# A change to a kernel

A Trainium2 kernel in raw Bass. Each change is traced through the code before it is run; then its result is given, and at the end why.

## The inputs

From the reference program:

~~~python
kernel_name = 'mk_seq_postln_d1_jaxref_r4_d7c0d8'
~~~

The reference program's inputs, by name, type and shape:

~~~text
L0_attn_x: float32 [2, 4096, 256]
L0_attn_time_maa_x: float32 [1, 1, 256]
L0_attn_time_maa_w: float32 [1, 1, 256]
L0_attn_time_maa_k: float32 [1, 1, 256]
L0_attn_time_maa_v: float32 [1, 1, 256]
L0_attn_time_maa_r: float32 [1, 1, 256]
L0_attn_time_maa_w1: float32 [256, 128]
L0_attn_time_maa_w2: float32 [4, 32, 256]
L0_attn_time_decay: float32 [1, 1, 256]
L0_attn_time_decay_w1: float32 [256, 64]
L0_attn_time_decay_w2: float32 [64, 256]
L0_attn_time_faaaa: float32 [16, 16]
L0_attn_W_r: float32 [256, 256]
L0_attn_W_k: float32 [256, 256]
L0_attn_W_v: float32 [256, 256]
L0_attn_W_o: float32 [256, 256]
L0_attn_ln_g: float32 [256]
L0_attn_ln_b: float32 [256]
L0_ffn_gate_w: float32 [256, 32]
L0_ffn_gate_b: float32 [32]
L0_ffn_w1: float32 [32, 256, 1024]
L0_ffn_b1: float32 [32, 1024]
L0_ffn_w2: float32 [32, 1024, 256]
L0_ffn_b2: float32 [32, 256]
~~~

## The kernel

This version passes the check below. Parts that the changes do not touch are left out, as marked.

~~~python
from contextlib import ExitStack
import concourse.bass as bass
from concourse import mybir
F32 = mybir.dt.float32
BF16 = mybir.dt.bfloat16
F32R = mybir.dt.float32r
U32 = mybir.dt.uint32
ALU = mybir.AluOpType
ACT = mybir.ActivationFunctionType
AX = mybir.AxisListType
P = 128
BATCH = 2
LN_EPS = 1e-5
ROW_AT, WEIGHTS_AT, EXPERTS_AT, FIELDS = 0, 1, 3, 5
def stage_value(index, per_stage, within):
    return index * per_stage + within
def wait_from(eng, sem, value):
    if not isinstance(value, int) or value > 0:
        eng.wait_ge(sem, value)
def rwkv_moe(nc, x, maa_x, maa_w, maa_k, maa_v, maa_r, maa_w1, maa_w2, decay, decay_w1, decay_w2,
             faaaa, W_r, W_k, W_v, W_o, ln_g, ln_b, gate_w, gate_b, w1, b1, w2, b2, out):
    B, T, C = x.shape
    E = gate_w.shape[1]
    NTOK = B * T
    NSLOT = E * expert_slots(NTOK, E)
# ... lines 26 to 28 left out
    sums = nc.dram_tensor("sums", (spare_rows(NTOK, E) + NTOK, C), F32, kind="Internal").ap()
    xe_dram = nc.dram_tensor("expert_in_rows", (NSLOT, C + FIELDS), F32, kind="Internal").ap()
    whole = ExitStack()
    with whole:
        def keep_sb(name, shape, dt):
            return whole.enter_context(nc.sbuf_tensor(name, shape, dt))
        ident = keep_sb("ident", [P, P], F32)
# ... lines 36 to 49 left out
        last_norm(nc, sums, out_rows)
# ... lines 51 to 54 left out
def time_mix(nc, x_rows, sums, xe_dram, maa_x, maa_w, maa_k, maa_v, maa_r, maa_w1, maa_w2, decay,
             decay_w1, decay_w2, faaaa, W_r, W_k, W_v, W_o, ln_g, ln_b, gate_w, gate_b, ident,
             first_loads):
    NTOK, C = x_rows.shape
    H, HS = faaaa.shape
    MIX, DMIX, _ = maa_w2.shape
    DDEC = decay_w1.shape[1]
    E = gate_w.shape[1]
    NH = C // P
    HPH = P // HS
    TC = 512
    NCHUNK = NTOK // TC
    CPB = NCHUNK // BATCH
    TPC = TC // P
    NU = NH * HS
    QUAD = 4
    NQ = NU // QUAD
    QH = NQ // NH
    NPAIR = NU // 2
    LAG = 4
# ... lines 75 to 80 stand in the diff
    SKIP = 1 << 20
    assert NCHUNK % 2 == 0 and MIX * DMIX == P and NSLOT < SKIP
    with ExitStack() as ctx:
        def sb(name, shape, dt=F32):
            return ctx.enter_context(nc.sbuf_tensor(name, shape, dt))
        def psum(name, shape):
            return ctx.enter_context(nc.psum_tensor(name, shape, F32))
        def sem(name):
            return ctx.enter_context(nc.semaphore(name))
        mu_x = sb("mu_x", [P, NH])
# ... lines 91 to 93 left out
        g_col = sb("g_col", [P, NH])
        b_col = sb("b_col", [P, NH])
        eps_col = sb("eps_col", [P, 1])
# ... lines 97 to 104 left out
        wo_sb = sb("wo_sb", [P, NH, C])
        gate_sb = sb("gate_sb", [P, NH, E])
        gate_bias = sb("gate_bias", [P, E])
# ... lines 108 to 111 left out
        before = sb("before", [P, P], BF16)
        ones = sb("ones", [P, P], BF16)
        expert_id = sb("expert_id", [P, E])
# ... lines 115 to 131 left out
        S = sb("S", [P, RING, QUAD, TC + 1])
        carry = sb("carry", [P, NQ, QUAD])
        prod = sb("prod", [P, 2, QUAD, TC])
        y_sum = sb("y_sum", [P, NH, TC])
        yT = sb("yT", [P, NH, TC])
        y_tok = sb("y_tok", [P, TPC, C])
        x_res = sb("x_res", [P, TPC, C])
        x1_row = sb("x1_row", [P, TPC, C + FIELDS])
        stats = sb("stats", [P, TPC, 6])
        mv = sb("mv", [P, TPC, 2])
# ... lines 142 to 144 left out
        rstd = sb("rstd", [P, 2, TPC])
        offset = sb("offset", [P, 2, TPC])
        minus_mean = sb("minus_mean", [P, 2, TPC])
        logits = sb("logits", [P, TPC, E])
        top = sb("top", [P, TPC, 8])
        top_i = sb("top_i", [P, TPC, 8], U32)
        onehot = sb("onehot", [P, 2, TPC, E])
        hits = sb("hits", [P, TPC, E], BF16)
        seen = sb("seen", [P, E], BF16)
        scratch = sb("scratch", [P, 2, TPC, E])
        pos = sb("pos", [P, 2, TPC])
        fresh = sb("fresh", [P, E])
        sum_row = sb("sum_row", [P, TPC])
        slot_f = sb("slot_f", [P, TPC, 2])
        past = sb("past", [P, 2, TPC])
        put_slot = sb("put_slot", [P, TPC, 2], U32)
        gap = sb("gap", [P, TPC])
        ratio = sb("ratio", [P, TPC])
        half_col = sb("half_col", [P, 1])
        vb = psum("vb", [P, 2, 2, TC])
        ypsum = psum("ypsum", [P, TC])
        pa = psum("pa", [P, 2, TC])
        pc = psum("pc", [P, TC])
# ... lines 168 to 175 left out
        seen_set = sem("seen_set")
# ... lines 177 to 206 left out
        y_full = sem("y_full")
        y_summed = sem("y_summed")
        c_full = sem("c_full")
        c_drained = sem("c_drained")
        res_loaded = sem("res_loaded")
        x1_stored = sem("x1_stored")
        s_dve = sem("s_dve")
        squared = sem("squared")
        root_done = sem("root_done")
# ... lines 216 to 221 stand in the diff
        x1 = x1_row[:, :, 0:C]
        row_experts = x1_row[:, :, C + EXPERTS_AT:C + EXPERTS_AT + 2]
        row_weights = x1_row[:, :, C + WEIGHTS_AT:C + WEIGHTS_AT + 2]
        pick_raw = xm[:, 2].rearrange("p h t -> p (h t)").rearrange("p (j m) -> p j m", m=P)
        zeros = y_tok[:].rearrange("p q c -> p (q c)")
        w2_raw = x1[:, 0, :]
        wo_raw = xm[:, 1]
        def per_chan(v):
            return v.rearrange("(h p) -> p h", p=P)
# ... lines 231 to 268 left out
        XM_OF = {"w": 0, "k": 1, "v": 2, "r": 0}
# ... lines 270 to 278 left out
        NPLACE = 6
# ... lines 280 to 285 left out
        def wait_drained(eng, i, name):
            wait_from(eng, drained_sem(name), stage_value(i, NAB, FA[name] // 2 + 1))
        block = ctx.enter_context(nc.Block())
        @block.sync
        def _(sp):
            sp.dma_start(x_tok[:], x_rows[0:TC, :].rearrange("(q p) c -> p q c", p=P)).then_inc(x_loaded, 16)
            for to, of in loads[0::2]:
                sp.dma_start(to, of, allow_slow_non_contiguous=True).then_inc(s_w, 16)
# ... lines 294 to 301 left out
            def chunk_io(i, par, do_a, do_c, more_x=True):
                if do_c:
                    wait_from(sp, c_drained, stage_value(i - 1, NCF, 0) if isinstance(i, int)
                              else stage_value(i, NCF, -NCF))
                    sp.dma_start(x_res[:], x_rows[bass.ds(i * TC - TC, TC), :].rearrange("(q p) c -> p q c", p=P)
                                 ).then_inc(res_loaded, 16)
                if do_a:
                    if more_x:
                        sp.wait_ge(a_full, stage_value(i + 1, NA, NH))
                        sp.dma_start(x_tok[:], x_rows[bass.ds(i * TC + 2 * TC, TC), :]
                                     .rearrange("(q p) c -> p q c", p=P)).then_inc(x_loaded, 16)
                    stack_v(i + 1, 1 - par)
                if do_c:
                    store_x1(i - 1)
            def store_x1(c):
                sp.wait_ge(normed, stage_value(c, 2 * TPC, 2 * TPC))
                sp.dma_start(sums[bass.ds(SPARE + c * TC, TC), :].rearrange("(q p) c -> p q c", p=P), x1
                             ).then_inc(x1_stored, 16)
# ... lines 320 to 322 left out
            chunk_io(0, 0, True, False)
            chunk_io(1, 1, True, True)
            chunk_io(2, 0, True, True)
            with sp.Fori(1, NCHUNK // 2 - 2) as n:
                chunk_io(2 * n + 1, 1, True, True)
                chunk_io(2 * n + 2, 0, True, True)
            chunk_io(NCHUNK - 3, 1, True, True)
            chunk_io(NCHUNK - 2, 0, True, True, False)
            first_loads(sp)
            chunk_io(NCHUNK - 1, 1, False, True)
# ... lines 333 to 341 stand in the diff
            body(1, 1, True, True)
            body(2, 0, True, True)
            with eng.Fori(1, NCHUNK // 2 - 1) as n:
# ... lines 345 to 352 stand in the diff
            pe.wait_ge(s_w, 16 * len(loads))
            for half, bank in enumerate((pa[:, 0, :], pc)):
                pe.matmul(bank[:, 0:C + 2], to_jh[:], wo_raw[:, half, 0:C + 2], start=True, stop=True
                          ).then_inc(wo_ordered, 1)
            pe.wait_ge(wo_kept, 3 * NH)
            pe.wait_ge(wv_ordered, 1)
            pe.wait_ge(w1_set, NH + 1)
            pe.wait_ge(own_set, NH)
            pe.wait_ge(w2_set, 2 * MIX + 1)
# ... lines 362 to 364 left out
            def stage_a(i, par, s):
                if s == AT["x0"]:
                    pe.wait_ge(x_loaded, stage_value(i, 16, 16))
                for h in range(NH):
                    if s == AT[f"x{h}"]:
                        a_fill(i, f"x{h}")
                        for q in range(TPC):
                            last = pe.transpose(pa_of(f"x{h}")[:, q * P:(q + 1) * P], x_tok[:, q, h * P:(h + 1) * P],
                                                ident[:])
                        last.then_inc(a_full, 1)
                if s == AT["hid"]:
                    a_fill(i, "hid")
                    wait_drained(pe, i, "x1")
# ... lines 378 to 381 left out
                    for h in range(NH):
                        last = pe.matmul(pa_of("hid"), w1_before[:, h, :], xT[:, h, 0:TC], start=False,
                                         stop=h == NH - 1)
                    last.then_inc(a_full, 1)
                for f, n in enumerate(MIXES):
                    for h in range(NH):
                        if s == AT[f"m{n}{h}"]:
                            a_fill(i, f"m{n}{h}")
                            for k, (wp, hp) in enumerate(((0, 0), (1, 0), (0, 1))):
# ... lines 391 to 394 left out
                                last = pe.matmul(pa_of(f"m{n}{h}"), w2_sb[:, wp, f, h * P:(h + 1) * P],
                                                 hid_parts[:, hp, :], start=k == 0, stop=k == 2)
                            last.then_inc(a_full, 1)
                if s == AT["dw"]:
                    a_fill(i, "dw")
                    pe.wait_ge(mixed, stage_value(i, MIX * NH, NH))
                    for h in range(NH):
                        last = pe.matmul(pa_of("dw")[0:DDEC, :], dw1_sb[:, h, :], xm[:, XM_OF["w"], h, :],
                                         start=h == 0, stop=h == NH - 1)
                    last.then_inc(a_full, 1)
                for n, w_sb, order in (("K", wk_sb, 1), ("V", wv_sb, 2), ("R", wr_sb, 3)):
                    for h in range(NH):
                        if s == AT[f"{n}{h}"]:
                            a_fill(i, f"{n}{h}")
                            pe.wait_ge(mixed, stage_value(i, MIX * NH, (order + 1) * NH))
                            for g in range(NH):
                                last = pe.matmul(pa_of(f"{n}{h}"), w_sb[:, g, h * P:(h + 1) * P],
# ... lines 412 to 423 left out
            def c_fill(i, k):
                wait_from(pe, c_drained, stage_value(i, NCF, k))
            def stage_c(i, par, s):
                for k in range(2):
# ... lines 428 to 435 left out
                    if s == C_AT["back"] + k:
                        c_fill(i, 2 + k)
                        pe.wait_ge(normed, stage_value(i, 2 * TPC, TPC))
                        for h in range(NH):
                            for t in range(2):
                                last = pe.transpose(pc[:, h * 2 * P + t * P:h * 2 * P + (t + 1) * P],
                                                    y_tok[:, 2 * k + t, h * P:(h + 1) * P], ident[:])
                        last.then_inc(c_full, 1)
                    if s == C_AT[f"wo{k}"]:
                        c_fill(i, 4 + k)
                        for t in range(2):
                            for h in range(NH):
                                at = (2 * k + t) * P
                                last = pe.matmul(pc[:, t * C:(t + 1) * C], yT[:, h, at:at + P],
                                                 wo_sb[:, h, :], start=h == 0, stop=h == NH - 1)
                        last.then_inc(c_full, 1)
                    if s == C_AT["x1T"] + k:
                        c_fill(i, 6 + k)
                        pe.wait_ge(normed, stage_value(i, 2 * TPC, 2 * TPC))
                        for h in range(NH):
                            for t in range(2):
                                last = pe.transpose(pc[:, h * 2 * P + t * P:h * 2 * P + (t + 1) * P],
                                                    x1[:, 2 * k + t, h * P:(h + 1) * P], ident[:])
                        last.then_inc(c_full, 1)
                if s == C_AT["gate"]:
                    c_fill(i, 8)
                    for t in range(TPC):
                        for h in range(NH):
                            last = pe.matmul(pc[:, t * E:(t + 1) * E], yT[:, h, t * P:(t + 1) * P],
                                             gate_sb[:, h, :], start=h == 0, stop=h == NH - 1)
                    last.then_inc(c_full, 1)
                if s == C_AT["count"]:
                    c_fill(i, 9)
                    pe.wait_ge(s_dve, stage_value(i, NCH, HITS_AT))
                    wait_from(pe, seen_set, stage_value(i, 1, 0))
                    for t in range(TPC):
# ... lines 472 to 474 left out
                        last = pe.matmul(pc[:, t * E:(t + 1) * E], before[:], hits[:, t, :], start=False, stop=True)
                    last.then_inc(c_full, 1)
# ... lines 477 to 485 left out
            def reduce_y(i, par, q):
                half, jj = q // QH, q % QH
                pe.wait_ge(prod_done, stage_value(i, NQ, q + 1))
                if jj == 0:
                    wait_from(pe, y_summed, stage_value(i, NH, half))
                for g in range(QUAD):
                    last = pe.matmul(ypsum[32 * g:32 * g + 32, :], sum_y[:, jj, :], prod[:, q % 2, g, :],
                                     start=jj == 0, stop=False)
                last.then_inc(reduced, 1)
                if jj == QH - 1:
                    wait_drained(pe, i, f"B{half}")
                    pe.matmul(ypsum[:], ident[:], uT[:, par, half, :], start=False, stop=True).then_inc(y_full, 1)
            def body(i, par, do_a, do_c):
                for p in range(NPAIR):
# ... lines 500 to 502 left out
                        spread_v(i + 1, 1 - par, 0)
                    if do_a:
                        stage_a(i + 1, 1 - par, 2 * p)
                    if p in (LAG - 4, LAG - 2) and do_c:
                        reduce_y(i - 1, 1 - par, NQ + (p - LAG) // 2)
                    if p >= LAG and p % 2 == 0:
                        reduce_y(i, par, (p - LAG) // 2)
                    if do_c:
                        stage_c(i - 1, 1 - par, 2 * p)
                    if do_a:
# ... lines 513 to 523 stand in the diff
                    spread_v(i, par, 0)
            chunks(pe, body, first_a, last_c)
        @block.vector
        def _(dve):
            nc.vector.memset(zeros, 0.0).then_inc(s_zero, 1)
            nc.vector.memset(seen[:], 0.0).then_inc(s_const, 1)
            nc.vector.memset(carry[:], 0.0).then_inc(s_const, 1)
            nc.vector.memset(xT[:], 0.0).then_inc(s_const, 1)
            nc.vector.memset(eps_col[:], LN_EPS).then_inc(s_const, 1)
            nc.vector.memset(keep[:], 1.0).then_inc(s_const, 1)
            nc.vector.memset(half_col[:], 0.5).then_inc(s_const, 1)
            dve.wait_ge(s_const, N_CONST_POOL + 6)
            for b in range(NCHUNK // CPB):
                nc.vector.memset(keep[:, b * CPB:b * CPB + 1], 0.0).then_inc(s_const, 1)
            dve.wait_ge(s_w, 16 * len(loads))
            for g in range(NH):
                last = nc.vector.tensor_copy(
                    wv_sb[:, g, :].rearrange("p (a j h) -> p a j h", a=NH, j=HS),
                    xm[:, 0, g, 0:C].rearrange("p (a h j) -> p a j h", a=NH, j=HS))
            last.then_inc(wv_ordered, 1)
            dve.wait_ge(wo_ordered, NH)
            for half, bank in enumerate((pa[:, 0, :], pc)):
                nc.vector.tensor_copy(wo_sb[:, half, :], bank[:, 0:C]).then_inc(wo_kept, 1)
                nc.vector.tensor_copy(g_col[:, half:half + 1], bank[:, C:C + 1]).then_inc(wo_kept, 1)
                nc.vector.tensor_copy(b_col[:, half:half + 1], bank[:, C + 1:C + 2]).then_inc(wo_kept, 1)
# ... lines 549 to 551 left out
            for h in range(NH):
                nc.vector.tensor_scalar(sum_own[:, h, :], sum_head[:].rearrange("p j h -> p (j h)"),
                                        u_col[:, h:h + 1], None, ALU.mult).then_inc(own_set, 1)
# ... lines 555 to 558 left out
            nc.vector.tensor_tensor(w1_sb[:], w1_sb[:], w1_before[:], ALU.subtract).then_inc(w1_set, 1)
# ... lines 560 to 565 left out
            for f, rows in enumerate(blocks):
                nc.vector.tensor_tensor(w2_sb[rows, 1, f, :], w2_raw[rows], w2_sb[rows, 0, f, :].bitcast(F32),
                                        ALU.subtract).then_inc(w2_set, 1)
# ... lines 569 to 571 left out
            def stage_a(i, par, s):
# ... lines 573 to 610 left out
            def stage_c(i, par, s):
# ... lines 612 to 637 left out
                if s == C_AT["top"]:
                    dve.wait_ge(c_drained, stage_value(i, NCF, 9))
                    dve.sem_inc(wait_carrier, 1)
                    for t in range(TPC):
                        dve.max(top[:, t, :], logits[:, t, :]).then_inc(s_dve, 1)
                    chain(i, X1_AT + TPC)
                    dve.sem_inc(wait_carrier, 1)
                    for t in range(TPC):
                        dve.max_index(top_i[:, t, :], top[:, t, :], logits[:, t, :]).then_inc(s_dve, 1)
                    dve.tensor_tensor(gap[:], top[:, :, 1], top[:, :, 0], ALU.subtract).then_inc(s_dve, 1)
                    chain(i, GAP_AT)
                    dve.tensor_copy(row_experts, top_i[:, :, 0:2]).then_inc(s_dve, 1)
# ... lines 650 to 655 left out
                    dve.tensor_tensor(hits[:], onehot[:, 0], onehot[:, 1], ALU.add).then_inc(s_dve, 1)
                if s == C_AT["place"]:
                    dve.wait_ge(c_full, stage_value(i, NCF, 10))
                    for c in range(2):
                        dve.tensor_tensor(scratch[:, c], pc[:, 0:TPC * E].rearrange("p (t e) -> p t e", t=TPC),
                                          onehot[:, c], ALU.mult).then_inc(s_dve, 1)
                    wait_from(dve, seen_set, stage_value(i, 1, 0))
# ... lines 663 to 665 left out
                    wait_from(dve, placed, stage_value(i, NPLACE, 0))
                    dve.tensor_reduce(pos[:], scratch[:], AX.X, ALU.add).then_inc(c_drained, 1)
            def body(i, par, do_a, do_c):
                for p in range(NPAIR):
                    half = p // (NPAIR // NH)
                    q = p // 2
                    if do_a:
                        stage_a(i + 1, 1 - par, 2 * p)
# ... lines 674 to 676 left out
                    for g in range(2):
                        dve.wait_ge(vb_full, stage_value(i, NU, 2 * p + g + 1))
                        dve.tensor_tensor(vb[:, p % 2, g, :], vb[:, p % 2, g, :], kT[:, par, half, :], ALU.mult
                                          ).then_inc(kv_done, 1)
                    if p % 2 == 0:
                        dve.wait_ge(start_set, stage_value(i, NQ, q + 1))
                    for g in range(2):
                        line = S[:, q % RING, 2 * (p % 2) + g, :]
                        dve.wait_ge(kv_done, stage_value(i, NU, 2 * p + g + 1))
                        dve.tensor_tensor_scan(line[:, 1:TC + 1], wT[:, par, half, :], vb[:, p % 2, g, :],
                                               line[:, 0:1], ALU.mult, ALU.add).then_inc(scanned, 1)
                    if do_c:
                        stage_c(i - 1, 1 - par, 2 * p)
                    if do_a:
# ... lines 691 to 697 stand in the diff
                act.dma_start(to, of, allow_slow_non_contiguous=True).then_inc(s_w, 16)
            act.wait_ge(s_w, 16 * len(loads))
            act.wait_ge(wo_kept, 3 * NH)
            act.wait_ge(s_const, N_CONST)
            def drain(i, name):
                act.wait_ge(a_full, stage_value(i, NA, FA[name] + 1))
            def fill(k):
                if k == 0:
                    act.wait_ge(s_zero, 1)
                row = k * FILL
                if row < NSLOT:
                    n = min(FILL, NSLOT - row)
                    act.dma_start(xe_dram[row:row + n, :].rearrange("(p q) c -> p q c", q=FQ),
                                  zeros[0:n // FQ, None, 0:C + FIELDS].to_broadcast([n // FQ, FQ, C + FIELDS])
                                  ).then_inc(s_fill, 16)
                elif k == FILLS - 1:
                    act.dma_start(sums[0:SPARE, :].rearrange("(p q) c -> p q c", p=P),
                                  zeros[:, None, 0:C].to_broadcast([P, SPARE // P, C])).then_inc(s_fill, 16)
            def stage_a(i, par, s):
                if isinstance(i, int) and i == 0 and s in FILL_SLOTS:
                    fill(FILL_SLOTS.index(s))
                if isinstance(i, int) and i == 0 and s == SLOTS - 1:
                    set_start(0, 0, 0)
                if s == 0:
                    wait_from(act, mixed, stage_value(i, MIX * NH, 0))
                    wait_from(act, drained_sem("x1"), stage_value(i, NAB, FA["x1"] // 2 + 1 - NAB))
# ... lines 724 to 727 left out
                for h in range(NH):
                    if s == AT[f"x{h}"]:
                        drain(i, f"x{h}")
                        act.activation(xT[:, h, 1:TC + 1], pa_of(f"x{h}"), ACT.Copy).then_inc(drained_sem(f"x{h}"), 1)
                if s == AT["hid"]:
                    drain(i, "hid")
                    act.activation(pa_of("hid"), pa_of("hid"), ACT.Tanh).then_inc(hid_set, 1)
                    act.wait_ge(hid_set, stage_value(i, 1, 1))
                    act.activation(hid_parts[:, 0, :], pa_of("hid"), ACT.Copy).then_inc(hid_split, 1)
                for f, n in enumerate(MIXES):
                    for h in range(NH):
                        if s == AT[f"m{n}{h}"] and n not in DVE_MIXES:
# ... lines 740 to 742 left out
                            act.activation(xm[:, XM_OF[n], h, :], pa_of(f"m{n}{h}"), ACT.Identity,
                                           bias=mu[:, f, h:h + 1]).then_inc(drained_sem(f"m{n}{h}"), 1)
# ... lines 745 to 768 left out
            def stage_c(i, par, s):
                for k in range(2):
                    if s == C_AT["turn"] + k:
# ... lines 772 to 774 left out
                        for t in range(2):
                            ins = act.activation(y_tok[:, 2 * k + t, :], pc[:, t * C:(t + 1) * C], ACT.Copy,
                                                 accum_out=total[:, 2 * k + t:2 * k + t + 1])
                        ins.then_inc(c_drained, 1)
                    if s == C_AT["back"] + k:
                        act.wait_ge(c_full, stage_value(i, NCF, 3 + k))
                        for h in range(NH):
                            ins = act.activation(yT[:, h, 2 * k * P:(2 * k + 2) * P], pc[:, h * 2 * P:(h + 1) * 2 * P],
# ... lines 783 to 788 left out
                if s == C_AT["stat1"]:
# ... lines 790 to 792 left out
                    for t in range(TPC):
                        ins = act.activation(squares[:, t, :], y_tok[:, t, :], ACT.Square,
                                             bias=minus_mean[:, 0, t:t + 1], accum_out=square[:, t:t + 1])
# ... lines 796 to 804 left out
                for which, (name, rows, ready) in enumerate((("norm1", y_tok, LN1_AT), ("norm2", x1, X1_AT))):
                    if s == C_AT[name]:
                        act.wait_ge(s_dve, stage_value(i, NCH, ready))
                        act.wait_ge(mean_kept, stage_value(i, 2, which + 1))
                        for t in range(TPC):
                            act.activation(offset[:, which, t:t + 1], minus_mean[:, which, t:t + 1], ACT.Copy,
                                           scale=rstd[:, which, t:t + 1]).then_inc(offset_set, 1)
                        act.wait_ge(offset_set, stage_value(i, 2 * TPC, (which + 1) * TPC))
                        for t in range(TPC):
                            act.activation(rows[:, t, :], rows[:, t, :], ACT.Identity, bias=offset[:, which, t:t + 1],
                                           scale=rstd[:, which, t:t + 1]).then_inc(normed, 1)
                if s == C_AT["ratio"]:
                    act.wait_ge(s_dve, stage_value(i, NCH, GAP_AT))
                    act.activation(ratio[:], gap[:], ACT.Tanh, scale=0.5).then_inc(tanh_done, 1)
# ... lines 819 to 822 left out
            def set_start(i, par, q):
                wait_from(act, prod_done, stage_value(i, NQ, q + 1 - RING))
                wait_from(act, carried, stage_value(i, NQ, q + 1 - NQ))
# ... lines 826 to 829 left out
            def save_last(i, q):
                act.wait_ge(scanned, stage_value(i, NU, QUAD * (q + 1)))
                act.wait_ge(start_set, stage_value(i, NQ, q + 1))
                act.activation(carry[:, q, :], S[:, q % RING, :, TC], ACT.Copy).then_inc(carried, 1)
            def keep_y(i, half):
                act.wait_ge(y_full, stage_value(i, NH, half + 1))
                act.activation(y_sum[:, half, :], ypsum[:], ACT.Copy).then_inc(y_summed, 1)
            def body(i, par, do_a, do_c):
                for p in range(NPAIR):
# ... lines 839 to 842 left out
                    if p == LAG - 1 and do_c:
                        keep_y(i - 1, 1)
                    if p == LAG + 2 * QH:
                        keep_y(i, 0)
                    if p % 2 == 0 and q + 1 < NQ:
# ... lines 848 to 850 left out
                    if do_a:
                        stage_a(i + 1, 1 - par, 2 * p)
                    if p == NPAIR - 2 and do_a:
                        set_start(i + 1, 1 - par, 0)
                    if do_c:
                        stage_c(i - 1, 1 - par, 2 * p)
                    if do_a:
                        stage_a(i + 1, 1 - par, 2 * p + 1)
                    if do_c:
# ... lines 860 to 869 stand in the diff
            done = [0]
            def const(ins):
                done[0] += 1
                ins.then_inc(pool_const, 1)
                pool.wait_ge(pool_const, done[0])
            def indicator(t, view, conditions):
                const(pool.memset(t, 1.0))
                for pattern, start, step, comparison in conditions:
                    const(pool.affine_select(out=view, in_=view, pattern=pattern, compare_op=comparison,
                                             fill=0.0, base=start, channel_multiplier=step))
            indicator(to_jh[:], to_jh[:].rearrange("p (j h) -> p j h", h=HPH),
                      [([[-1, HS], [-HS, HPH]], 0, 1, ALU.is_equal)])
            indicator(ident[:], ident[:], [([[-1, P]], 0, 1, ALU.is_equal)])
            for part in range(2):
                rows = pick_raw[part * (P // 2):(part + 1) * (P // 2)]
                indicator(rows, rows.rearrange("p j (h i) -> p j h i", h=HPH),
                          [([[-HPH, JG], [-1, HPH], [0, HS]], 0, 1, ALU.is_equal)])
            indicator(sum_head[:], sum_head[:], [([[0, HS], [-HS, HPH]], 0, 1, ALU.is_ge),
                                                 ([[0, HS], [HS, HPH]], HS - 1, -1, ALU.is_ge)])
            sy = sum_y[:].rearrange("p a (b h) -> p a b h", h=HPH)
            indicator(sum_y[:], sy, [([[0, QUAD], [0, QUAD], [-HS, HPH]], 0, 1, ALU.is_ge),
                                     ([[0, QUAD], [0, QUAD], [HS, HPH]], HS - 1, -1, ALU.is_ge),
                                     ([[1, QUAD], [-1, QUAD], [0, HPH]], 0, 0, ALU.is_equal)])
            indicator(before[:], before[:], [([[1, P]], 0, -1, ALU.is_gt)])
# ... lines 894 to 898 left out
            def stage_a(i, par, s):
                if s == AT["x1"] + 1:
                    pool.wait_ge(xx_done, stage_value(i, 1, 1))
                for f, n in enumerate(MIXES):
                    for h in range(NH):
                        if s == AT[f"m{n}{h}"] + 1:
                            wait_drained(pool, i, f"m{n}{h}")
                            m = xm[:, XM_OF[n], h, :]
                            if n not in DVE_MIXES:
                                pool.tensor_tensor(m, m, xx[:, h, :], ALU.mult).then_inc(weighed, 1)
                                pool.wait_ge(weighed, stage_value(i, MIX * NH - NSHORT, f * NH + h + 1 - NSHORT))
                            pool.tensor_tensor(m, m, xT[:, h, 1:TC + 1], ALU.add).then_inc(mixed, 1)
# ... lines 911 to 915 left out
            def multiply(i, par, q):
                half = q // QH
                pool.wait_ge(scanned, stage_value(i, NU, QUAD * (q + 1)))
                wait_from(pool, reduced, stage_value(i, NQ, q - 1))
# ... lines 920 to 922 left out
            def stage_c(i, par, s):
                if s == C_AT["scatter"]:
                    pool.wait_ge(fresh_set, stage_value(i, 1, 1))
                    pool.tensor_tensor(seen[:], seen[:], fresh[:], ALU.add).then_inc(seen_set, 1)
                    pool.wait_ge(c_drained, stage_value(i, NCF, 10))
                    wait_from(pool, scattered, stage_value(i, 16 * 2 * TPC, 0))
                    pool.sem_inc(wait_carrier, 1)
                    pool.tensor_scalar(past[:], pos[:], float(CAP), float(SKIP), ALU.is_ge, ALU.mult
                                       ).then_inc(placed, 1)
                    pool.tensor_scalar(slot_f[:], row_experts, float(CAP), None, ALU.mult).then_inc(placed, 1)
                    pool.tensor_copy(x1_row[:, :, C + ROW_AT], sum_row[:]).then_inc(placed, 1)
                    pool.wait_ge(placed, stage_value(i, NPLACE, 3))
                    pool.tensor_tensor(past[:], past[:], pos[:], ALU.add).then_inc(placed, 1)
                    pool.tensor_scalar(sum_row[:], sum_row[:], float(TC), None, ALU.add).then_inc(row_moved, 1)
                    pool.wait_ge(placed, stage_value(i, NPLACE, 4))
                    pool.tensor_tensor(slot_f[:], slot_f[:], past[:].rearrange("p c t -> p t c"), ALU.add
                                       ).then_inc(placed, 1)
                    pool.wait_ge(placed, stage_value(i, NPLACE, 5))
                    pool.sem_inc(wait_carrier, 1)
                    pool.tensor_copy(put_slot[:], slot_f[:]).then_inc(placed, 1)
                    pool.wait_ge(weights_set, stage_value(i, 2, 2))
                    pool.wait_ge(placed, stage_value(i, NPLACE, NPLACE))
                    pool.wait_ge(row_moved, stage_value(i, 1, 1))
                    if isinstance(i, int) and i == 0:
                        pool.wait_ge(s_fill, 16 * FILLS)
                    pool.sem_inc(wait_carrier, 1)
                    for t in range(TPC):
                        for c in range(2):
                            pool.indirect_dma_start(
                                out=xe_dram[:, :],
                                out_offset=bass.IndirectOffsetOnAxis(ap=put_slot[:, t, c:c + 1], axis=0),
                                in_=x1_row[:, t, :], in_offset=None, bounds_check=NSLOT - 1, oob_is_err=False
                            ).then_inc(scattered, 16)
            def body(i, par, do_a, do_c):
                for p in range(NPAIR):
                    if do_a:
                        stage_a(i + 1, 1 - par, 2 * p)
                    if do_c:
                        stage_c(i - 1, 1 - par, 2 * p)
                    if do_a:
                        stage_a(i + 1, 1 - par, 2 * p + 1)
                    if p % 2 == 1:
# ... lines 965 to 971 stand in the diff
    CAP = xe_dram.shape[0] // E
    NSUM = sums.shape[0]
    KC = C // P
    FC = F // P
    TILES = -(-CAP // P)
    FULL = CAP // P
    REST = CAP - FULL * P
    HC = (CAP + 1) // 2
    assert 2 * HC == CAP + 1
    TURNS = [(t, min(t + 2, TILES)) for t in range(0, TILES, 2)]
# ... lines 982 to 984 left out
    BR = E * FC // P
    HALF_F = FC // 2
    assert E % 2 == 0 and KC == 2 and TILES >= 4
    def rows_of(t):
        return min(P, CAP - t * P)
    def rows_added(t):
        return -(-rows_of(t) // 16) * 16
    with ExitStack() as ctx:
# ... lines 993 to 996 left out
        def sem(name):
            return ctx.enter_context(nc.semaphore(name))
# ... lines 999 to 1004 left out
        expert_id = sb("expert_no", [P, E])
# ... lines 1006 to 1038 left out
        turned = sem("turned")
# ... lines 1040 to 1258 left out
def last_norm(nc, sums, out_rows):
    NTOK, C = out_rows.shape
    SPARE = sums.shape[0] - NTOK
    GT = 4
    RING = 8
# ... lines 1264 to 1268 left out
        def sem(name):
            return ctx.enter_context(nc.semaphore(name))
        rows = sb("rows", [P, RING, GT, C])
        stats = sb("l_stats", [P, RING, GT, 6])
        mv = sb("l_mv", [P, RING, GT, 2])
        rstd = sb("l_rstd", [P, RING, GT])
        offset = sb("l_offset", [P, RING, GT])
        eps_col = sb("l_eps", [P, 1])
# ... lines 1277 to 1364 left out
~~~

## The check

Each version is built for the chip and then run in the instruction-level simulator with its race detector on. The run must end, and the outputs must be finite and agree with the reference within bounds. A version can fail by a data race, a semaphore race, a deadlock, NaN or inf, wrong values, a read of memory that it has not written, or a refusal by the build. The simulator fills memory that was never written with NaN and refuses most reads of bytes that still belong to an earlier tile. The race detector takes semaphore waits and drains, with what follows from them, as order. Queue order serves between TensorE's matmuls and transposes, except in the row-tile case below; on another engine it does not order a compute instruction's write after an earlier compute instruction's read, whatever the distance. It also counts as data races, when nothing orders them, two engines on one PSUM bank and 32-partition quadrant, reads included; two matmuls from different row tiles of one tiling mode into one bank and quadrant; and two Pool instructions in which different Q7 cores both read or both write the same 16 partitions, the cores being counted from each operand's start partition. A wait on an engine's compute instruction covers its earlier compute instructions. Most reads of SBUF or PSUM bytes last written under another tensor's name are refused, padding included.

## Change 1, to the kernel above

~~~diff
--- before.py
+++ after.py
@@ -75,6 +75,7 @@
     RING = 4
     JG = HS // 2
     SLOTS = 2 * NPAIR
+    HALF = TC // 2
     CAP = expert_slots(NTOK, E)
     NSLOT = E * CAP
     SPARE = spare_rows(NTOK, E)
@@ -216,6 +217,25 @@
         normed = sem("normed")
         tanh_done = sem("tanh_done")
         weights_set = sem("weights_set")
+        half_turned = sem("half_turned")
+        half_measured = sem("half_measured")
+        half_mean = sem("half_mean")
+        half_rooted = sem("half_rooted")
+        half_inverted = sem("half_inverted")
+        half_normed = sem("half_normed")
+        half_back = sem("half_back")
+        half_ready = sem("half_ready")
+        half_mixed = sem("half_mixed")
+        half_added = sem("half_added")
+        half_gated = sem("half_gated")
+        half_chosen = sem("half_chosen")
+        half_hits = sem("half_hits")
+        half_tanh = sem("half_tanh")
+        half_weights = sem("half_weights")
+        half_counted = sem("half_counted")
+        half_found = sem("half_found")
+        half_placed = sem("half_placed")
+        rows_set = sem("rows_set")
         placed = sem("placed")
         row_moved = sem("row_moved")
         scattered = sem("scattered")
@@ -333,9 +353,12 @@
             sp.wait_ge(c_drained, stage_value(NCHUNK - 1, NCF, 0))
             sp.dma_start(x_res[:], x_rows[NTOK - TC:NTOK, :]
                          .rearrange("(q p) c -> p q c", p=P)).then_inc(res_loaded, 16)
-            store_x1(NCHUNK - 1)
-            sp.wait_ge(x1_stored, 16 * NCHUNK)
-        def chunks(eng, body, stage_a, stage_c):
+            for k in range(2):
+                sp.wait_ge(half_normed, TPC + 2 * (k + 1))
+                sp.dma_start(sums[SPARE + (NCHUNK - 1) * TC + k * HALF:SPARE + (NCHUNK - 1) * TC + (k + 1) * HALF, :]
+                             .rearrange("(q p) c -> p q c", p=P), x1[:, 2 * k:2 * k + 2, :]).then_inc(x1_stored, 16)
+            sp.wait_ge(x1_stored, 16 * (NCHUNK + 1))
+        def chunks(eng, body, stage_a, tail):
             for s in range(SLOTS):
                 stage_a(0, 0, s)
             body(0, 0, True, False)
@@ -345,8 +368,7 @@
                 body(2 * n + 1, 1, True, True)
                 body(2 * n + 2, 0, True, True)
             body(NCHUNK - 1, 1, False, True)
-            for s in range(SLOTS + 1):
-                stage_c(NCHUNK - 1, 1, s)
+            tail(NCHUNK - 1, 1)
         @block.tensor
         def _(pe):
             pe.wait_ge(s_const, N_CONST)
@@ -513,11 +535,55 @@
                         stage_a(i + 1, 1 - par, 2 * p + 1)
                     if do_c:
                         stage_c(i - 1, 1 - par, 2 * p + 1)
-            def last_c(i, par, s):
-                if s == 0:
-                    for q in (NQ - 2, NQ - 1):
-                        reduce_y(i, par, q)
-                stage_c(i, par, s)
+            def last_c(i, par):
+                for q in (NQ - 2, NQ - 1):
+                    reduce_y(i, par, q)
+                pe.wait_ge(y_summed, stage_value(i, NH, NH))
+                for k in range(2):
+                    for t in range(2):
+                        for h in range(NH):
+                            last = pe.transpose(pa[:, k, t * C + h * P:t * C + (h + 1) * P],
+                                                y_sum[:, h, (2 * k + t) * P:(2 * k + t + 1) * P], ident[:])
+                    last.then_inc(half_turned, 1)
+                for k in range(2):
+                    pe.wait_ge(half_normed, 2 * (k + 1))
+                    for h in range(NH):
+                        for t in range(2):
+                            last = pe.transpose(pa[:, k, h * 2 * P + t * P:h * 2 * P + (t + 1) * P],
+                                                y_tok[:, 2 * k + t, h * P:(h + 1) * P], ident[:])
+                    last.then_inc(half_back, 1)
+                for k in range(2):
+                    pe.wait_ge(half_ready, k + 1)
+                    for t in range(2):
+                        for h in range(NH):
+                            at = (2 * k + t) * P
+                            last = pe.matmul(pa[:, k, t * C:(t + 1) * C], yT[:, h, at:at + P],
+                                             wo_sb[:, h, :], start=h == 0, stop=h == NH - 1)
+                    last.then_inc(half_mixed, 1)
+                for k in range(2):
+                    pe.wait_ge(half_normed, TPC + 2 * (k + 1))
+                    for h in range(NH):
+                        for t in range(2):
+                            last = pe.transpose(pa[:, k, h * 2 * P + t * P:h * 2 * P + (t + 1) * P],
+                                                x1[:, 2 * k + t, h * P:(h + 1) * P], ident[:])
+                    last.then_inc(half_back, 1)
+                c_fill(i, 0)
+                for k in range(2):
+                    pe.wait_ge(half_ready, 2 + k + 1)
+                    for t in range(2 * k, 2 * k + 2):
+                        for h in range(NH):
+                            last = pe.matmul(pc[:, t * E:(t + 1) * E], yT[:, h, t * P:(t + 1) * P],
+                                             gate_sb[:, h, :], start=h == 0, stop=h == NH - 1)
+                    last.then_inc(half_gated, 1)
+                wait_from(pe, seen_set, stage_value(i, 1, 0))
+                for k in range(2):
+                    pe.wait_ge(half_hits, k + 1)
+                    for t in range(2 * k, 2 * k + 2):
+                        pe.matmul(pa[:, k, t * E:(t + 1) * E], ones[:], seen[:], start=True, stop=False)
+                        for b in range(t):
+                            pe.matmul(pa[:, k, t * E:(t + 1) * E], ones[:], hits[:, b, :], start=False, stop=False)
+                        last = pe.matmul(pa[:, k, t * E:(t + 1) * E], before[:], hits[:, t, :], start=False, stop=True)
+                    last.then_inc(half_counted, 1)
             def first_a(i, par, s):
                 stage_a(i, par, s)
                 if s == SLOTS - 1:
@@ -691,7 +757,79 @@
                         stage_a(i + 1, 1 - par, 2 * p + 1)
                     if do_c:
                         stage_c(i - 1, 1 - par, 2 * p + 1)
-            chunks(dve, body, stage_a, stage_c)
+            def last_c(i, par):
+                def measure(src, k, which):
+                    for t in range(2 * k, 2 * k + 2):
+                        dve.bn_stats(stats[:, t, :], src(t)).then_inc(half_measured, 1)
+                    dve.wait_ge(half_measured, which * TPC + 2 * (k + 1))
+                    dve.sem_inc(wait_carrier, 1)
+                    for t in range(2 * k, 2 * k + 2):
+                        dve.bn_aggr(mv[:, t, :], stats[:, t, :]).then_inc(half_mean, 1)
+                def normalize(to, src, k, which):
+                    dve.wait_ge(half_rooted, which * 2 + k + 1)
+                    dve.reciprocal(rstd[:, which, 2 * k:2 * k + 2], rstd[:, which, 2 * k:2 * k + 2]
+                                   ).then_inc(half_inverted, 1)
+                    dve.wait_ge(half_inverted, which * 2 + k + 1)
+                    for t in range(2 * k, 2 * k + 2):
+                        dve.tensor_scalar(to(t), src(t), mv[:, t, 0:1], rstd[:, which, t:t + 1],
+                                          ALU.subtract, ALU.mult).then_inc(half_normed, 1)
+                def turned(t):
+                    return pa[:, t // 2, (t % 2) * C:(t % 2 + 1) * C]
+                for k in range(2):
+                    dve.wait_ge(half_turned, k + 1)
+                    measure(turned, k, 0)
+                for k in range(2):
+                    normalize(lambda t: y_tok[:, t, :], turned, k, 0)
+                dve.wait_ge(res_loaded, stage_value(i, 16, 16))
+                wait_from(dve, x1_stored, stage_value(i, 16, 0))
+                wait_from(dve, scattered, stage_value(i, 16 * 2 * TPC, 0))
+                for k in range(2):
+                    dve.wait_ge(half_mixed, k + 1)
+                    dve.tensor_tensor(x1[:, 2 * k:2 * k + 2, :], pa[:, k, :].rearrange("p (t c) -> p t c", t=2),
+                                      x_res[:, 2 * k:2 * k + 2, :], ALU.add).then_inc(half_added, 1)
+                    dve.wait_ge(half_added, k + 1)
+                    measure(lambda t: x1[:, t, :], k, 1)
+                for k in range(2):
+                    normalize(lambda t: x1[:, t, :], lambda t: x1[:, t, :], k, 1)
+                wait_from(dve, placed, stage_value(i, NPLACE, 0))
+                for k in range(2):
+                    two = slice(2 * k, 2 * k + 2)
+                    at = 8 * k
+                    dve.wait_ge(half_gated, k + 1)
+                    dve.tensor_tensor(logits[:, two], pc[:, 2 * k * E:(2 * k + 2) * E]
+                                      .rearrange("p (t e) -> p t e", t=2),
+                                      gate_bias[:, None, :].to_broadcast([P, 2, E]), ALU.add).then_inc(half_chosen, 1)
+                    dve.wait_ge(half_chosen, at + 1)
+                    dve.sem_inc(wait_carrier, 1)
+                    for t in range(2 * k, 2 * k + 2):
+                        dve.max(top[:, t, :], logits[:, t, :]).then_inc(half_chosen, 1)
+                    dve.wait_ge(half_chosen, at + 3)
+                    dve.sem_inc(wait_carrier, 1)
+                    for t in range(2 * k, 2 * k + 2):
+                        dve.max_index(top_i[:, t, :], top[:, t, :], logits[:, t, :]).then_inc(half_chosen, 1)
+                    dve.tensor_tensor(gap[:, two], top[:, two, 1], top[:, two, 0], ALU.subtract
+                                      ).then_inc(half_chosen, 1)
+                    dve.wait_ge(half_chosen, at + 6)
+                    dve.tensor_copy(row_experts[:, two], top_i[:, two, 0:2]).then_inc(half_chosen, 1)
+                    dve.wait_ge(half_chosen, at + 7)
+                    dve.tensor_tensor(onehot[:, 0, two], expert_id[:, None, :].to_broadcast([P, 2, E]),
+                                      row_experts[:, two, 0:1].to_broadcast([P, 2, E]), ALU.is_equal)
+                    dve.tensor_tensor(onehot[:, 1, two], expert_id[:, None, :].to_broadcast([P, 2, E]),
+                                      row_experts[:, two, 1:2].to_broadcast([P, 2, E]), ALU.is_equal
+                                      ).then_inc(half_chosen, 1)
+                    dve.wait_ge(half_chosen, at + 8)
+                    dve.tensor_tensor(hits[:, two], onehot[:, 0, two], onehot[:, 1, two], ALU.add
+                                      ).then_inc(half_hits, 1)
+                for k in range(2):
+                    two = slice(2 * k, 2 * k + 2)
+                    dve.wait_ge(half_counted, k + 1)
+                    for c in range(2):
+                        last = dve.tensor_tensor(scratch[:, c, two], pa[:, k, 2 * k * E:(2 * k + 2) * E]
+                                                 .rearrange("p (t e) -> p t e", t=2), onehot[:, c, two], ALU.mult)
+                    last.then_inc(half_found, 1)
+                    dve.wait_ge(half_found, 2 * k + 1)
+                    dve.tensor_reduce(pos[:, :, two], scratch[:, :, two], AX.X, ALU.add).then_inc(half_found, 1)
+            chunks(dve, body, stage_a, last_c)
         @block.scalar
         def _(act):
             for to, of in loads[1::2]:
@@ -860,10 +998,34 @@
                         stage_c(i - 1, 1 - par, 2 * p + 1)
                     if p == NPAIR - 1:
                         save_last(i, q)
-            def last_c(i, par, s):
-                if s == 0:
-                    keep_y(i, 1)
-                stage_c(i, par, s)
+            def last_c(i, par):
+                def root(k, which):
+                    act.wait_ge(half_mean, which * TPC + 2 * (k + 1))
+                    act.activation(rstd[:, which, 2 * k:2 * k + 2], mv[:, 2 * k:2 * k + 2, 1], ACT.Sqrt,
+                                   bias=eps_col[:, 0:1]).then_inc(half_rooted, 1)
+                keep_y(i, 1)
+                for k in range(2):
+                    root(k, 0)
+                for k in range(2):
+                    act.wait_ge(half_back, k + 1)
+                    for h in range(NH):
+                        ins = act.activation(yT[:, h, k * HALF:(k + 1) * HALF], pa[:, k, h * HALF:(h + 1) * HALF],
+                                             ACT.Identity, bias=b_col[:, h:h + 1], scale=g_col[:, h:h + 1])
+                    ins.then_inc(half_ready, 1)
+                for k in range(2):
+                    root(k, 1)
+                for k in range(2):
+                    act.wait_ge(half_back, 2 + k + 1)
+                    act.activation(yT[:, :, k * HALF:(k + 1) * HALF], pa[:, k, :].rearrange("p (h t) -> p h t", h=NH),
+                                   ACT.Copy).then_inc(half_ready, 1)
+                for k in range(2):
+                    act.wait_ge(half_chosen, 8 * k + 6)
+                    act.activation(ratio[:, 2 * k:2 * k + 2], gap[:, 2 * k:2 * k + 2], ACT.Tanh, scale=0.5
+                                   ).then_inc(half_tanh, 1)
+                    act.wait_ge(half_tanh, k + 1)
+                    for c, sign in enumerate((-0.5, 0.5)):
+                        act.activation(row_weights[:, 2 * k:2 * k + 2, c], ratio[:, 2 * k:2 * k + 2], ACT.Identity,
+                                       bias=half_col[:, 0:1], scale=sign).then_inc(half_weights, 1)
             chunks(act, body, stage_a, last_c)
         @block.gpsimd
         def _(pool):
@@ -965,7 +1127,43 @@
                         multiply(i, par, p // 2)
                     if do_c:
                         stage_c(i - 1, 1 - par, 2 * p + 1)
-            chunks(pool, body, stage_a, stage_c)
+            def last_c(i, par):
+                wait_from(pool, scattered, stage_value(i, 16 * 2 * TPC, 0))
+                pool.wait_ge(row_moved, i)
+                pool.sem_inc(wait_carrier, 1)
+                pool.tensor_copy(x1_row[:, :, C + ROW_AT], sum_row[:]).then_inc(rows_set, 1)
+                for k in range(2):
+                    two = slice(2 * k, 2 * k + 2)
+                    at = 5 * k
+                    pool.wait_ge(half_chosen, 8 * k + 7)
+                    pool.sem_inc(wait_carrier, 1)
+                    pool.tensor_scalar(slot_f[:, two], row_experts[:, two], float(CAP), None, ALU.mult
+                                       ).then_inc(half_placed, 1)
+                    pool.wait_ge(half_found, 2 * k + 2)
+                    pool.sem_inc(wait_carrier, 1)
+                    pool.tensor_scalar(past[:, :, two], pos[:, :, two], float(CAP), float(SKIP), ALU.is_ge, ALU.mult
+                                       ).then_inc(half_placed, 1)
+                    pool.wait_ge(half_placed, at + 2)
+                    pool.tensor_tensor(past[:, :, two], past[:, :, two], pos[:, :, two], ALU.add
+                                       ).then_inc(half_placed, 1)
+                    pool.wait_ge(half_placed, at + 3)
+                    pool.tensor_tensor(slot_f[:, two], slot_f[:, two], past[:, :, two].rearrange("p c t -> p t c"),
+                                       ALU.add).then_inc(half_placed, 1)
+                    pool.wait_ge(half_placed, at + 4)
+                    pool.sem_inc(wait_carrier, 1)
+                    pool.tensor_copy(put_slot[:, two], slot_f[:, two]).then_inc(half_placed, 1)
+                    pool.wait_ge(half_weights, 2 * (k + 1))
+                    pool.wait_ge(half_placed, at + 5)
+                    pool.wait_ge(rows_set, 1)
+                    pool.sem_inc(wait_carrier, 1)
+                    for t in range(2 * k, 2 * k + 2):
+                        for c in range(2):
+                            pool.indirect_dma_start(
+                                out=xe_dram[:, :],
+                                out_offset=bass.IndirectOffsetOnAxis(ap=put_slot[:, t, c:c + 1], axis=0),
+                                in_=x1_row[:, t, :], in_offset=None, bounds_check=NSLOT - 1, oob_is_err=False
+                            ).then_inc(scattered, 16)
+            chunks(pool, body, stage_a, last_c)
             pool.wait_ge(scattered, 16 * 2 * TPC * NCHUNK)
 def experts(nc, xe_dram, sums, w2, b2, ident, b1_rows, b1_loaded, w1_raw, w1_loaded, load_w1):
     E, F, C = w2.shape
~~~

### Trace

1. Hunks, in order.
- Line 78: constant `HALF = TC // 2` = 256.
- Semaphores: 19 new, `half_turned` to `rows_set`.
- SP: the last `store_x1` becomes two stores gated by `half_normed`; the final `x1_stored` target becomes 16·(NCHUNK+1); `chunks` takes `tail`.
- `chunks`: the last chunk's `stage_c` loop is replaced by `tail(NCHUNK - 1, 1)`.
- PE `last_c`: writes `pa[:, k]` four times per half (turn, back, Wo, x1T), then `pc` (gate), then `pa[:, k]` (count).
- DVE `last_c`: stats, normalize, residual add, top-2, positions; reads `pa` and `pc`.
- ACT `last_c`: roots, `yT` copies out of `pa`, tanh, weights.
- Pool `last_c`: slots and scatter, per half.

2. Shapes and banks. `KC == 2` with `KC = C // P` gives C = 256, NH = 2, TPC = 4. `vb` [P,2,2,512] fp32 takes 4 banks, `ypsum` 1, `pa` 2, `pc` 1. So `pa[:, 0]` and `pa[:, 1]` are separate banks, while `pc` is a single bank of 512 columns. No buffer is added. The 19 semaphores add to a total that cannot be formed from the printed lines; the hardware has 256.

3. SP counts. Earlier stores number NCHUNK−1 (`store_x1(i - 1)` for i = 1 … NCHUNK−1), plus two, giving 16·(NCHUNK+1), which matches. `half_normed` runs 2, 4 for the first norm and 6, 8 for the second; SP waits at 6 and 8, after `x1` tiles 0–1 and 2–3 are normalized. Could DVE's wait on `x1_stored` at 16·(NCHUNK−1) be met by a new store? The new stores need `half_normed` ≥ 6, which DVE raises only after that wait. Closed.

4. First PE writes into `pa`. The last stage A readers belong to `body(NCHUNK - 2)`. PE's `reduce_y` ends each half with `wait_drained(pe, i, f"B{half}")`; `drained_sem` and the `FA` order are left out, so this place is not decided here. `y_sum` is read after `pe.wait_ge(y_summed, stage_value(i, NH, NH))`, raised by `keep_y(i, 1)`.

5. `pa[:, k]` hand-offs, k = 0 then 1.
- Turn: PE raises `half_turned` to k+1; DVE waits on it, then `bn_stats` and `tensor_scalar` read `turned(t)`.
- Back: PE waits `half_normed` ≥ 2(k+1), which covers DVE's reads of bank k. For k = 0 DVE may still read bank 1, a different bank.
- ACT reads bank k after `half_back` ≥ k+1; PE's Wo matmul waits `half_ready` ≥ k+1.
- DVE's add reads bank k after `half_mixed`; PE's x1T transposes wait `half_normed` ≥ 6, 8, later DVE instructions.
- ACT's second copy waits `half_back` ≥ 3, 4. The count matmuls into bank k follow PE's waits `half_ready` ≥ 3 and 4.
- DVE reads the counts of bank k after `half_counted` ≥ k+1, while PE writes bank 1−k at most.
Each hand-off on `pa` has its wait.

6. `rstd` and `mv`. ACT's `root` waits `half_mean` ≥ 2, 4, then 6, 8; DVE waits `half_rooted` ≥ 1, 2, 3, 4, then `half_inverted`. The second `bn_aggr` overwrites `mv[:, t]` read by `root(k, 0)`; DVE waited on `half_rooted` for that read. It also overwrites what DVE's own `normalize` read; the path `half_normed` → `half_back` → `half_ready` → `half_mixed` orders it. The second `bn_stats` over `stats` is ordered by the same path. `yT` is rewritten after `half_back` ≥ 3, a PE instruction later than the Wo matmuls that read it.

7. Gate into `pc`. PE:
`pe.wait_ge(half_ready, 2 + k + 1)`, then `pe.matmul(pc[:, t * E:(t + 1) * E], ...)` for t = 2k, 2k+1, then `last.then_inc(half_gated, 1)`.
DVE:
`dve.wait_ge(half_gated, k + 1)`, then `dve.tensor_tensor(logits[:, two], pc[:, 2 * k * E:(2 * k + 2) * E] ...)`.
Trip k = 0: PE writes columns 0 … 2E on all 128 partitions (the stationary operand is 128 columns of `yT`) and raises `half_gated` to 1. DVE then reads columns 0 … 2E of `pc`.
Trip k = 1: PE waits only on `half_ready` ≥ 4 and writes columns 2E … 4E of the same bank, same four quadrants.
Question: does anything order DVE's k = 0 read against PE's k = 1 write?
- Read after write: DVE's read waits `half_gated` ≥ 1, raised by the last k = 0 matmul. The k = 1 matmuls come later in PE's queue, so that wait does not cover them.
- Write after read: `half_ready` = 4 comes from ACT's second copy for k = 1, which depends on `half_back` ≥ 4, thus on `half_normed` ≥ 8. That DVE instruction precedes the `pc` read in DVE's stream. It says nothing about the read.
- `c_fill(i, 0)` waits on `c_drained` for the previous chunk only, once, before both trips.
- PE's first wait on a later DVE instruction is `half_hits` ≥ 1, placed after both gate trips.
The two accesses are unordered. The columns are disjoint, but the Trainium skill, "PSUM — Partial Sum Buffer", states that two engines on one bank and quadrant collide even at disjoint columns, and the check counts that pair as a data race. The replaced `stage_c` wrote all four tiles before one `c_full` increment, so this overlap is new.

8. Top-2 counts. `half_chosen` per half: logits 1, max 2–3, max_index 4–5, gap 6, `row_experts` 7, onehot 8. The waits at+1, +3, +6, +7, +8 agree, as do ACT's 8k+6 and Pool's 8k+7. Only DVE's compute instructions increment it, so no value is ambiguous.

9. Count matmuls. For k = 1, t = 2, 3 read `hits[:, b]` for b < t, all written by `half_hits` = 2. `seen` is read after the `seen_set` wait. Each t group ends before the next `start=True`, which clears bits and keeps the finished data.

10. Pool. `half_found` goes 1, 2 and 3, 4; Pool waits 2 and 4. `half_placed` has five increments per half, matching at+2 … at+5. `half_weights` gives 2 per half. The `ROW_AT` column write follows the `scattered` wait; `sum_row` follows `row_moved` ≥ i. Scatters total 2·TPC for this chunk, so the final `scattered` target holds. The `x1` rows scattered are ordered through `half_chosen`, later DVE work than `normalize`.

11. Removed waits. No printed line waits on `normed`, `c_full` or `placed` for the last chunk any more; SP's `c_drained` wait asks only for the previous chunk's total. No wait cycle shows in the printed lines.

12. Weighing. Counts agree, and the `pa` hand-offs close. The one fault found is step 7: DVE's read of `pc` for k = 0 and PE's gate matmuls for k = 1 share a bank and all quadrants with no wait in either direction. The missing order is a property of the waits, so it holds on every schedule. The forecast is a PSUM bank conflict reported as a data race in the tail.

Verdict before the run: it fails with a data race (chance of passing: 6 in 100).

### Result

The version failed with a data race.

~~~text
PsumBankConflict: PSUM bank conflict (core 0): DVE READ(pc) and the earlier PE WRITE(pc) both use PSUM bank 7, partitions 0-31, and nothing orders them: the earlier instruction is PE instruction #2772 and engine DVE is only synchronized with PE instructions through #2768.
Prior Instruction I-2055 :  PE Matmult out=[dt.float32@pc_set+96:[[512, 128], [1, 32]]] in=[dt.float32@gate_sb_set+32:[[64, 128], [1, 32]], dt.float32@yT_set+896:[[1024, 128], [1, 128]]] start_tensor_calc=False stop_tensor_calc=True tile_size=(128, 128) tile_position=(0, 0)  update:S[half_gated]++1
Current Instruction I-3783 : DVE TensorTensor wait:S[half_gated]>=1 out=[dt.float32@logits_set:[[128, 128], [1, 64]]] in=[dt.float32@pc_set:[[512, 128], [1, 64]], dt.float32@gate_bias_set:[[32, 128], [0, 2], [1, 32]]] op=AluOpType.add  update:S[half_chosen]++1
~~~

## Trying a fix

Step 7 found this fault. PE's I-2055 is the last gate matmul of trip k = 0; DVE's I-3783 waits for `half_gated` ≥ 1 and reads `pc` in bank 7. DVE is synchronized through PE #2768 only, so #2772, a k = 1 gate write, is unordered. Each half needs its own bank: `pa[:, k]`.

~~~diff
--- before.py
+++ after.py
@@ -568,10 +568,9 @@
                                                 x1[:, 2 * k + t, h * P:(h + 1) * P], ident[:])
                     last.then_inc(half_back, 1)
-                c_fill(i, 0)
                 for k in range(2):
                     pe.wait_ge(half_ready, 2 + k + 1)
                     for t in range(2 * k, 2 * k + 2):
                         for h in range(NH):
-                            last = pe.matmul(pc[:, t * E:(t + 1) * E], yT[:, h, t * P:(t + 1) * P],
+                            last = pe.matmul(pa[:, k, t * E:(t + 1) * E], yT[:, h, t * P:(t + 1) * P],
                                              gate_sb[:, h, :], start=h == 0, stop=h == NH - 1)
                     last.then_inc(half_gated, 1)
@@ -797,5 +796,5 @@
                     at = 8 * k
                     dve.wait_ge(half_gated, k + 1)
-                    dve.tensor_tensor(logits[:, two], pc[:, 2 * k * E:(2 * k + 2) * E]
+                    dve.tensor_tensor(logits[:, two], pa[:, k, 2 * k * E:(2 * k + 2) * E]
                                       .rearrange("p (t e) -> p t e", t=2),
                                       gate_bias[:, None, :].to_broadcast([P, 2, E]), ALU.add).then_inc(half_chosen, 1)
~~~

`half_ready` ≥ 3 + k puts the gate write after ACT's read of `pa[:, k]`; `half_hits` ≥ k + 1 puts the count write after DVE's logits read of that bank. The other half uses the other bank. No count or space changes, and `c_fill(i, 0)` goes because the tail no longer writes `pc`. The remaining risk is a later tail fault that this stop hid; the printed waits on `half_chosen`, `half_found` and `half_placed` agree, so a pass is expected. Chance of passing: 86 in 100.

The patched version passed the check.

The run confirms that the bank conflict is gone and that no second fault was behind it; the patched version was not run on a chip. The patch cures the fault and keeps the overlap of the halves. The cause misreads I-2055: its output `pc_set+96` is t = 3 at E = 32, so it is the last gate matmul of trip k = 1, the message's #2772, and not of trip k = 0. Nor does each half need its own bank: a PE wait for `half_chosen` ≥ 1 before the k = 1 gate matmuls would also have ordered this pair, at the price of the overlap.

## Why change 1 failed

The rule stands in the check and in the Trainium skill, "PSUM — Partial Sum Buffer": two engines on one bank and quadrant collide, even at disjoint columns. In the passing kernel's `stage_c`, all four gate tiles precede one `c_full` increment, and `c_fill` holds PE's next write back. On a chip an overlap in time would raise a collision error, and the logits read could return wrong data, by that page; this was not run.

The trace in hindsight. The forecast before the first run was right. Step 7 decided it and holds: it tested both directions of the pair. Step 4 rested on the left-out `drained_sem` and `FA` lines, and step 2 could not form the semaphore total. The patched version keeps the first `pa` writes and all 19 semaphores, so the check accepts both; that settles nothing about the chip. Step 2 took C = 256 from an assert in `experts`; the message's strides (`gate_sb` row 64, `yT` row 1024) confirm NH = 2. The trace named no second fault, and none showed.

To carry over. When a stage is split into halves so that a consumer starts on half 0 while TensorE writes half 1, check that the two halves' PSUM outputs share no bank and quadrant, or that a wait orders the consumer's read and the write; disjoint columns of one bank and quadrant still conflict.
